# A change to a kernel

A Trainium2 kernel in raw Bass. Each change is traced through the code before it is run; then its result is given, and at the end why.

## The inputs

From the reference program:

~~~python
kernel_name = 'mk_xattn_ffn_d2_seqx_r8_8b6f01'
~~~

The reference program's inputs, by name, type and shape:

~~~text
x: float32 [4, 256, 512]
ctx_1024: float32 [4, 64, 128]
_lenS2: int32 [4]
mask_SxS2_ff0: float32 [256, 64]
L0_ffn_gate_q: int32 [1792, 512]
L0_ffn_gate_s: float32 [1792, 4]
L0_ffn_up_q: int32 [1792, 512]
L0_ffn_up_s: float32 [1792, 4]
L0_ffn_down_q: int32 [512, 1792]
L0_ffn_down_s: float32 [512, 14]
L1_xattn_L_sy: float32 [64, 64]
L1_xattn_L_gy_w: float32 [64, 128]
L1_xattn_L_gy_b: float32 [64]
L1_xattn_L_yy_w: float32 [512, 64]
L1_xattn_L_yy_b: float32 [512]
L1_xattn_L_ys: float32 [256, 512]
L1_xattn_L_ss: float32 [256, 64]
L1_xattn_L_gs_w: float32 [256, 128]
L1_xattn_L_gs_b: float32 [256]
L1_xattn_Wa_s: float32 [64, 64]
L1_xattn_Wa_h: float32 [64, 128]
L1_xattn_ba: float32 [64]
L1_xattn_conv_w: float32 [10, 1, 101]
L1_xattn_Wa_f: float32 [64, 10]
L1_xattn_va: float32 [64]
L1_ffn_gate_w: float32 [16, 512]
L1_ffn_u: float32 [896, 512]
L1_ffn_g: float32 [896, 512]
L1_ffn_d: float32 [512, 896]
~~~

## The kernel

This version passes the check below. Parts that the changes do not touch are left out, as marked.

~~~python
from contextlib import ExitStack
import numpy as np
import concourse.bass as bass
from concourse import mybir
ALU = mybir.AluOpType
ACT = mybir.ActivationFunctionType
F32 = mybir.dt.float32
F16 = mybir.dt.float16
BF16 = mybir.dt.bfloat16
I32 = mybir.dt.int32
U32 = mybir.dt.uint32
AX = mybir.AxisListType
P = 128
B, S, H = 4, 256, 512
T, D = 64, 128
NCH = 2
CL = S // NCH
KT = H // P
HEADS, HD = 32, 16
I0, IT0 = 1792, 14
NE, EI = 16, 56
I1, IT1 = NE * EI, NE * EI // P
WSCALE = 256.0
J = 64
KW = 101
FCH = 10
TH = T // 2
# ... lines 28 to 68 left out
def build(nc, a, out):
    with ExitStack() as ctx:
        def sb(name, shape, dt=F32):
            return ctx.enter_context(nc.sbuf_tensor(name, shape, dt))
# ... lines 73 to 75 left out
        xn = sb("xn", [P, 2, H])
        xT = sb("xT", [P, KT, B * CL])
# ... lines 78 to 80 left out
        vareps = sb("vareps", [P, 1])
# ... lines 82 to 89 left out
        wbig = sb("wbig", [P, 2 * KT * I0 + IT0 * H])
        sscale = sb("sscale", [P, 2, I0])
        interT = sb("interT", [P, IT0, B * CL])
        tanh_sb = sb("tanh_sb", [P, 2, 512])
        act_sb = sb("act_sb", [P, 2, 512])
# ... lines 95 to 98 left out
        ident = sb("ident", [P, P])
# ... lines 100 to 107 left out
        lsyT = sb("lsyT", [J, J])
# ... lines 109 to 125 left out
        hy = sb("hy", [P, 2, J])
# ... lines 127 to 147 left out
        ex = sb("ex", [P, 2, 8])
        rinv = sb("rinv", [P, 2, B])
# ... lines 150 to 153 left out
        sh = sb("sh", [J, B], F16)
        sl = sb("sl", [J, B], F16)
        qv = krep[:, 0, :, :].rearrange("p b t -> p (b t)").rearrange("p (i b t) -> p i b t", i=2, b=B)
        tfi = sb("tfi", [J, 8])
        xs = sb("xs", [J, 2, 12])
        ab = sb("ab", [J, 8])
# ... lines 160 to 171 stand in the diff
        shist = reuse[0:J, S * 8:S * 12].rearrange("p (l b) -> p l b", b=B)
        uT = reuse[0:J + 1, S * 12:S * 12 + B * CL].rearrange("p (b l) -> p b l", b=B)
        def in_tiles(ap, k):
            return ap.rearrange("p (k o) -> p k o", k=k)
        rin_free = rin[:].rearrange("p l b -> p (l b)").rearrange("p (g n) -> p g n", g=4)
        scores = [interT[:, 0:4, :], rin_free]
# ... lines 178 to 182 left out
        ahist2 = ahist.rearrange("p (i two) b -> p i two b", two=2)
        shist2 = shist.rearrange("p (i two) b -> p i two b", two=2)
        rin2 = rin[:].rearrange("p (i two) b -> p i two b", two=2)
        bank = [ctx.enter_context(nc.psum_tensor(f"bank{i}", [P, 512], F32)) for i in range(8)]
        nw = KT * I0
        words = wbig[:].bitcast(F16).rearrange("p (n two) -> p two n", two=2)
        wg, wu, wd = [[in_tiles(words[:, part, lo:hi], k) for part in (1, 0)]
                      for lo, hi, k in ((0, nw, KT), (nw, 2 * nw, KT), (2 * nw, 2 * nw + IT0 * H, IT0))]
# ... lines 191 to 202 stand in the diff
            product_ready high_ready low_ready low_odd xl_ready act_ready ih_ready gu_done th_done inter_done down_done x_added
            rec_done rin_ready
            vbd_zero setup_v setup_mm setup_ps setup_cp setup_a mask_ready scale_ready
# ... lines 206 to 212 stand in the diff
        x_in = [sem(f"s_x{i}") for i in range(2)]
        block = ctx.enter_context(nc.Block())
        SETUP = 25
        DPART = [(0, 3), (3, 6), (6, 9), (9, 12), (12, 14)]
        LAST = 8 + len(DPART) - 1
        STEPS = 10
        def weight_slice(n):
            if n < 8:
                lo, size = n * I0, I0
            else:
                i0, i1 = DPART[n - 8]
                lo, size = 2 * nw + i0 * H, (i1 - i0) * H
# ... lines 225 to 235 left out
        def chunk_steps(c, tile_steps):
            tiles = [tile_steps(c * B + b) for b in range(B)]
            for b in range(B):
                for j in range(STEPS):
                    if c == 0 and b > 0 and j < STEPS // 2:
                        continue
                    next(tiles[b])
                    yield
                    if c == 0 and b + 1 < B and j >= STEPS // 2:
                        next(tiles[b + 1])
                        yield
        @block.sync
        def _(sp):
# ... lines 249 to 283 left out
            for h in range(2):
                small_loads.append((ba2[h * J:(h + 1) * J, :], a["ba"]))
                small_loads.append((va2[h * J:(h + 1) * J, :], a["va"]))
                small_loads.append((wasT[:, h * J:(h + 1) * J], a["WasT"]))
                small_loads.append((lens2[h:h + 1, :], a["lens"].rearrange("b o -> o b")))
            assert len(small_loads) == SETUP
            for dst, src in small_loads:
                sp.dma_start(dst, src).then_inc(s["setup_in"], 16)
# ... lines 292 to 304 stand in the diff
        def _(pool):
            nc.gpsimd.memset(vbd[:], 0.0).then_inc(s["pchain"], 1)
            nc.gpsimd.memset(onesb[:], 1.0)
# ... lines 308 to 312 left out
            def rstd_of(n):
                pool.wait_ge(s["mv_ready"], n + 1)
                nc.gpsimd.tensor_scalar(vareps[:], mv[:, n % 2, 1:2], EPS, None, ALU.add).then_inc(s["vareps_ready"], 1)
                pool.wait_ge(s["vareps_ready"], n + 1)
                nc.gpsimd.tensor_tensor(rstd[:, n % 2, :], vareps[:], minus_half[:], ALU.pow).then_inc(s["rstd_ready"], 1)
            pool.wait_ge(s["attn_in"], 16 * 12)
            def low_part(n):
                product, _, high, low = weight_slice(n)
# ... lines 321 to 330 left out
            def attention(k):
# ... lines 332 to 340 left out
                for g in range(4):
# ... lines 342 to 344 left out
                    yield
                yield
            rstd_of(0)
            for _ in chunk_steps(0, attention):
                pass
# ... lines 350 to 357 stand in the diff
                            next(other, None)
# ... lines 359 to 365 stand in the diff
            nc.gpsimd.tensor_scalar(lssT[:, 0:J], lssT[:, 0:J], 0.5, None, ALU.mult)
            nc.gpsimd.tensor_scalar(lssT[:, 2 * J:4 * J], lssT[:, 2 * J:4 * J], 0.5, None, ALU.mult)
            nc.gpsimd.tensor_scalar(lsyT[:], lsyT[:], 0.5, None, ALU.mult)
            nc.gpsimd.tensor_scalar(wasT[:], wasT[:], 0.5, None, ALU.mult)
            nc.gpsimd.tensor_scalar(lgsT[:, J:2 * J], lgsT[:, J:2 * J], 2.0, None, ALU.mult).then_inc(s["scale_ready"], 1)
            nc.gpsimd.memset(xs[:], 0.0)
            nc.gpsimd.memset(s2[:], 0.0).then_inc(s["s_ready"], 1)
# ... lines 373 to 377 left out
            nc.gpsimd.memset(uT[J:J + 1, :, :], 1.0).then_inc(s["pchain"], 1)
            pool.wait_ge(s["pchain"], 4)
            nc.gpsimd.tensor_copy(vah[0:J, 0, :], va2[0:J, 0:1].broadcast_to([J, TH]))
            nc.gpsimd.tensor_copy(vae[0:J, 0, :], va2[0:J, 0:1].broadcast_to([J, B])).then_inc(s["pchain"], 1)
            pool.wait_ge(s["pchain"], 5)
            nc.gpsimd.tensor_copy(vah[J:P, 1, :], va2[J:P, 0:1].broadcast_to([J, TH]))
# ... lines 384 to 403 stand in the diff
            def link(ins):
                chain[0] += 1
                ins.then_inc(s["chain"], 1)
                dve.wait_ge(s["chain"], chain[0])
            def layernorm(n, k):
                if n >= 2:
                    dve.wait_ge(s["tr_done"], n - 1)
                q = n % 2
                link(nc.vector.bn_stats(stats[:, q, :], x_sb[:, k, :]))
                nc.vector.bn_aggr(mv[:, q, :], stats[:, q, :]).then_inc(s["mv_ready"], 1)
                dve.wait_ge(s["rstd_ready"], n + 1)
                nc.vector.tensor_scalar(xn[:, q, :], x_sb[:, k, :], mv[:, q, 0:1], rstd[:, q, 0:1],
                                        ALU.subtract, ALU.mult).then_inc(s["ln_ready"], 1)
            def dequantise(n):
                product, integers, _, _ = weight_slice(n)
# ... lines 419 to 421 left out
            def low_part(n):
                product, _, high, low = weight_slice(n)
# ... lines 424 to 429 left out
            def attention(k):
# ... lines 431 to 462 left out
                nc.vector.tensor_tensor(x_sb[:, k, :], x_sb[:, k, :], otmp, ALU.add).then_inc(s["attn_done"], 1)
                dve.wait_ge(s["attn_done"], k + 1)
                yield
            def swiglu(base, tiles, expert_weights, other=None):
                for it in range(tiles):
                    n = base + it
                    if other is not None:
                        for _ in range(3):
                            next(other, None)
                    dve.wait_ge(s["th_done"], n + 1)
                    q = n % 2
# ... lines 474 to 485 stand in the diff
                added[0] += 1
                nc.vector.scalar_tensor_tensor(x_sb[:, k, :], bk[:], scale, x_sb[:, k, :], ALU.mult, ALU.add).then_inc(s["x_added"], 1)
                dve.wait_ge(s["x_added"], added[0])
            dve.wait_ge(x_in[0], 16)
            layernorm(0, 0)
# ... lines 491 to 545 left out
            with dve.Fori(0, S // 2) as i:
                for par in range(2):
# ... lines 548 to 566 left out
                    nc.vector.tensor_tensor(by_half(ahn[:]), by_half(bank[7][:, 0:8]), norm, ALU.mult).then_inc(s["ahn_ready"], 1)
                    dve.wait_ge(s["prod_ready"], l + 1)
                    nc.vector.tensor_tensor(gat[:], g1[:], rs[:], ALU.add).then_inc(s["g_ready"], 1)
                    dve.wait_ge(s["ahn_ready"], l + 1)
                    spread(0).then_inc(s["q0_ready"], 1)
                    dve.wait_ge(s["kept"], l + 1)
                    spread(1).then_inc(s["q1_ready"], 1)
                    dve.wait_ge(s["tg_ready"], l + 1)
                    nc.vector.scalar_tensor_tensor(ab[:], tfi[:], 1.0, xs[:, par, 0:8], ALU.add, ALU.mult).then_inc(s["ab_ready"], 1)
                    dve.wait_ge(s["ab_ready"], l + 1)
                    nc.vector.scalar_tensor_tensor(xs[:, 1 - par, 0:4], ab[:, 0:4], 0.5, ab[:, 4:8], ALU.mult, ALU.add).then_inc(s["c_ready"], 1)
                    dve.wait_ge(s["tc_ready"], l + 1)
                    nc.vector.scalar_tensor_tensor(s2[:, 1 - par, :], xs[:, par, 8:12], 1.0, tc_sb[:], ALU.add, ALU.mult).then_inc(s["s_ready"], 1)
# ... lines 580 to 620 stand in the diff
                nc.scalar.activation(high, product, ACT.Copy).then_inc(s["high_ready"], 1)
            def attention(k):
                c, b = divmod(k, B)
                n = ln_of(k)
                act.wait_ge(s["tr_done"], n + 1)
                if b > 0:
                    act.wait_ge(s["score_done"], KT * k)
                nc.scalar.activation(xT_tile[c],
                                     attention_bank(k, 0, n)[:].rearrange("p (k t) -> p k t", k=KT), ACT.Copy).then_inc(s["xT_ready"], 1)
                yield
                sc = scores_of(k)
                for kt in range(KT):
                    act.wait_ge(s["sub_done"], k * KT + kt + 1)
                    nc.scalar.activation(sc[:, kt, :], sc[:, kt, :], ACT.Exp).then_inc(s["exp_done"], 1)
                    yield
                for g in range(4):
# ... lines 637 to 640 left out
                    nc.scalar.activation(pT[c][:, n % 2, :], attention_bank(k, 2, n)[:], ACT.Copy).then_inc(s["pt_copied"], 1)
                    for n in slices_at(k, g):
                        high_part(n)
                    yield
                yield
            def hidden_high(n, it):
# ... lines 647 to 653 stand in the diff
                        for _ in range(3):
# ... lines 655 to 667 stand in the diff
            def gates_input(c, b):
                k = c * B + b
                n = 4 * B + k
                act.wait_ge(s["tr_done"], n + 1)
                if k >= 2:
                    act.wait_ge(s["rec_done"], k - 1)
                nc.scalar.activation(xT_rec[k % 2], bank[n % 2][:].rearrange("p (k t) -> p k t", k=KT), ACT.Copy).then_inc(s["xT_ready"], 1)
                yield
                act.wait_ge(s["rec_done"], k + 1)
                for gp in range(2):
                    last = nc.scalar.activation(rin[:, c * CL:(c + 1) * CL, gp * B + b:gp * B + b + 1],
                                                bank[(6 if c == 0 else 2) + b % 2][:, gp * CL:(gp + 1) * CL].unsqueeze(2), ACT.Identity,
                                                bias=gbias[:, gp:gp + 1], scale=gscale[:, gp:gp + 1])
                last.then_inc(s["rin_ready"], 1)
                yield
            def between():
                for b in range(B):
                    yield from gates_input(0, b)
                act.wait_ge(s["setup_mm"], 1)
                act.wait_ge(s["setup_in"], 16 * SETUP)
                nc.scalar.activation(u_sb[:], bank[7][0:KW, 0:J], ACT.Copy)
                nc.scalar.activation(enc[:], bank[7][:, J:J + P], ACT.Identity, bias=ba2[:, 0:1])
                nc.scalar.activation(hy[:], bank[7][:, J + P:J + 2 * P].rearrange("p (h g) -> p h g", h=2), ACT.Copy)
                nc.scalar.activation(hg[:], bank[6][:].rearrange("p (h g) -> p h g", h=2), ACT.Copy).then_inc(s["setup_cp"], 1)
                yield
                act.wait_ge(s["setup_mm"], 2)
                nc.scalar.activation(uh[:], bank[6][:, 0:256].rearrange("p (h g) -> p h g", h=2), ACT.Copy).then_inc(s["setup_cp"], 1)
                yield
# ... lines 696 to 701 left out
            for gp in range(2):
                last = nc.scalar.activation(gbias[:, gp:gp + 1], gbias[:, gp:gp + 1], ACT.Copy, scale=gscale[:, gp:gp + 1])
# ... lines 704 to 709 left out
            with act.Fori(0, S // 2) as i:
                for par in range(2):
                    l = i * 2 + par
                    act.wait_ge(s["pre_done"], l + 1)
                    nc.scalar.activation(th_hi, bank[par][:, 0:P], ACT.Tanh).then_inc(s["th_s"], 1)
                    nc.scalar.activation(th, bank[par][:, 0:P], ACT.Tanh).then_inc(s["th_full"], 1)
                    act.wait_ge(s["et_done"], l + 1)
                    act.wait_ge(s["mx_ready"], l + 1)
                    nc.scalar.activation(eh[:], bank[3][:, 0:8], ACT.Exp, bias=nmx[:, 0:1]).then_inc(s["eh_ready"], 1)
                    nc.scalar.activation(ex[:, par, :], bank[3][:, 0:8], ACT.Exp, bias=nmx[:, 0:1]).then_inc(s["ex_ready"], 1)
                    act.wait_ge(s["g_ready"], l + 1)
                    nc.scalar.activation(xs[:, par, 4:12], gat[J:P, :], ACT.Tanh, scale=0.5)
                    nc.scalar.activation(tfi[:], gat[0:J, :], ACT.Tanh, scale=0.5).then_inc(s["tg_ready"], 1)
# ... lines 723 to 746 stand in the diff
            def transposes(n):
                pe.wait_ge(s["ln_ready"], n + 1)
                if n >= 2:
                    pe.wait_ge(s["xT_ready"], n - 1)
                for kt in range(KT):
                    last = nc.tensor.transpose(bank[n % 2][:, kt * P:(kt + 1) * P], xn[:, n % 2, kt * P:(kt + 1) * P], ident[:])
                last.then_inc(s["tr_done"], 1)
            def attention(k):
                c, b = divmod(k, B)
                n_ln = ln_of(k)
                pe.wait_ge(s["ln_ready"], n_ln + 1)
                if n_ln >= 2:
                    pe.wait_ge(s["xT_ready"], n_ln - 1)
                for kt in range(KT):
                    last = nc.tensor.transpose(attention_bank(k, 0, n_ln)[:, kt * P:(kt + 1) * P], xn[:, n_ln % 2, kt * P:(kt + 1) * P], ident[:])
# ... lines 762 to 773 left out
                for g in range(5):
                    if g < 4:
# ... lines 776 to 781 left out
                        for j in range(4):
                            last = nc.tensor.transpose(attention_bank(k, 2, n)[:, j * P:(j + 1) * P], sc[:, g, j * P:(j + 1) * P], ident[:])
                        last.then_inc(s["pt_done"], 1)
                    if g >= 1:
# ... lines 786 to 789 left out
                        for j in range(4):
                            p = 4 * (g - 1) + j
                            last = mm(bank[6 + p // 8][:, (p % 8) * 34:(p % 8) * 34 + 34], pT[c][:, n % 2, j * P:(j + 1) * P],
# ... lines 793 to 823 stand in the diff
                transposes(n)
            def gates_input(c, b):
                k = c * B + b
                transposes(4 * B + k)
                yield
                pe.wait_ge(s["xT_ready"], 4 * B + k + 1)
                if c == 0 and b == 0:
                    pe.wait_ge(s["rec_in"], 48)
                    pe.wait_ge(s["x_added"], B)
                if b >= 2:
                    pe.wait_ge(s["rin_ready"], k - 1)
                for gp in range(2):
                    for kt in range(KT):
                        last = mm(bank[(6 if c == 0 else 2) + b % 2][:, gp * CL:(gp + 1) * CL], lys[:, kt, gp * P:(gp + 1) * P],
# ... lines 838 to 840 left out
            def between():
                for b in range(B):
                    yield from gates_input(0, b)
                pe.wait_ge(s["setup_in"], 16 * SETUP)
                pe.wait_ge(s["scale_ready"], 1)
                pe.wait_ge(s["rin_ready"], B)
                mm(bank[7][0:KW, 0:J], convw[:], wafT[:], start=True, stop=True)
                for h in range(2):
                    mm(bank[7][h * J:(h + 1) * J, J:J + P], wahT[:], ctxT[:, h, :], start=True, stop=True)
                    mm(bank[7][:, J + P + h * J:J + P + (h + 1) * J], ctxT[:, h, :], lgyT[:], start=True, stop=True)
                    last = mm(bank[6][:, h * 256:(h + 1) * 256], ctxT[:, h, :], lgsT[:], start=True, stop=True)
                last.then_inc(s["setup_mm"], 1)
                yield
                pe.wait_ge(s["setup_cp"], 1)
                for hi in range(2):
                    for ho in range(2):
# ... lines 857 to 883 stand in the diff
                input_transposes(B + b, b)
# ... lines 885 to 906 stand in the diff
            pe.wait_ge(s["part_ready"], 4)
            pe.wait_ge(s["hist_done"], 4)
            def masks():
                mm(bank[2][:, 0:T], bsel[:], maskb[:], start=True, stop=False, skip_group_check=True)
                mm(bank[3][:, 0:8], etl[:], etr[:], start=True, stop=False, skip_group_check=True)
# ... lines 912 to 916 left out
            with pe.Fori(0, S // 2) as i:
                for par in range(2):
# ... lines 919 to 923 left out
                    for gp in range(2):
                        for j, st in ((0, sh), (1, sh), (2, sh), (0, sl), (1, sl)):
                            last = mm(bank[6][:, 4 * gp:4 * gp + 4], lss3[:, j, gp * P:(gp + 1) * P], st[:],
# ... lines 927 to 941 left out
                    def gates(parts, e, first, final):
                        for gp in range(2):
                            for j in parts:
                                for h in range(2):
                                    ins = mm(bank[4][:, 4 * gp:4 * gp + 4], hg3[:, j, h, gp * P:(gp + 1) * P], e[:, 4 * h:4 * h + 4],
# ... lines 947 to 952 left out
                    for h in range(2):
                        last = mm(bank[5][:, 8:12], onesb[:], el[:, 4 * h:4 * h + 4], start=False, stop=True, skip_group_check=True)
                    last.then_inc(s["sum_done"], 1)
# ... lines 956 to 958 left out
                    mm(bank[7][:, 0:8], fwd[:, 0, :], el[:], start=False, stop=True).then_inc(s["ah_done"], 1)
                    masks()
                    context_part(1 - par)
                    for h in range(2):
                        pe.wait_ge(s[f"q{h}_ready"], l + 1)
                        mm(bank[1 - par][:, 0:P], uh[:, h, :], qv[:, h, :, :], start=False, stop=False, skip_group_check=True)
            pe.wait_ge(s["hist_done"], S + 4)
# ... lines 966 to 1000 stand in the diff
    i = {k: np.asarray(v) for k, v in inputs.items()}
    ctx = i["ctx_1024"]
    perm = np.concatenate([np.arange(q * J, (q + 1) * J) for q in (1, 2, 0, 3)])
# ... lines 1004 to 1028 left out
~~~

## The check

Each version is built for the chip and then run in the instruction-level simulator with its race detector on. The run must end, and the outputs must be finite and agree with the reference within bounds. A version can fail by a data race, a semaphore race, a deadlock, NaN or inf, wrong values, a read of memory that it has not written, or a refusal by the build. The simulator fills memory that was never written with NaN and refuses most reads of bytes that still belong to an earlier tile. The race detector takes semaphore waits and drains, with what follows from them, as order. Queue order serves between TensorE's matmuls and transposes, except in the row-tile case below; on another engine it does not order a compute instruction's write after an earlier compute instruction's read, whatever the distance. It also counts as data races, when nothing orders them, two engines on one PSUM bank and 32-partition quadrant, reads included; two matmuls from different row tiles of one tiling mode into one bank and quadrant; and two Pool instructions in which different Q7 cores both read or both write the same 16 partitions, the cores being counted from each operand's start partition. A wait on an engine's compute instruction covers its earlier compute instructions. Most reads of SBUF or PSUM bytes last written under another tensor's name are refused, padding included.

## Change 1, to the kernel above

~~~diff
--- before.py
+++ after.py
@@ -160,12 +160,6 @@
         tc_sb = sb("tc_sb", [J, B])
         s2 = sb("s2", [J, 2, B])
         gwT = sb("gwT", [P, KT, NE])
-        probs = sb("probs", [P, 2, NE])
-        top8 = sb("top8", [P, 2, 8])
-        idx8 = sb("idx8", [P, 2, 8], U32)
-        idxf = sb("idxf", [P, 2, 2])
-        small = sb("small", [P, 2, 4])
-        wsel = sb("wsel", [P, 2, 2, NE])
         iota = sb("iota", [P, NE])
         reuse = sscale[:].rearrange("p a b -> p (a b)")
         ahist = reuse[:, 0:S * 8].rearrange("p (l b) -> p l b", b=8)
@@ -191,12 +185,37 @@
         x_part = [in_tiles(xT[:].rearrange("p k t -> p (k t)").bitcast(F16)[:, i * KT * B * CL:(i + 1) * KT * B * CL], KT) for i in range(2)]
         i_part = [in_tiles(interT[:].rearrange("p k t -> p (k t)").bitcast(F16)[:, i * IT0 * B * CL:(i + 1) * IT0 * B * CL], IT0) for i in range(2)]
         m1 = KT * I1
-        w1g = wbig[:, 0:m1].rearrange("p (k o) -> p k o", k=KT)
-        w1u = wbig[:, m1:2 * m1].rearrange("p (k o) -> p k o", k=KT)
-        w1d = wbig[:, 2 * m1:2 * m1 + IT1 * H].rearrange("p (k o) -> p k o", k=IT1)
-        lyy = wbig[0:J + 1, 3 * m1 + I1:3 * m1 + I1 + H]
-        expert = wbig[0:NE, 3 * m1:3 * m1 + I1]
-        wT = wbig[0:NE, 3 * m1 + I1 + H:3 * m1 + I1 + H + B * CL]
+        w1_places = ((0, m1, KT), (m1, 2 * m1, KT), (2 * m1, 3 * m1, IT1))
+        w1_float = [in_tiles(wbig[:, lo:hi], k) for lo, hi, k in w1_places]
+        w1g, w1u, w1d = [[in_tiles(words[:, part, lo:hi], k) for part in (1, 0)] for lo, hi, k in w1_places]
+        place = [3 * m1]
+        def behind(n, rows=P):
+            place[0] += n
+            return wbig[0:rows, place[0] - n:place[0]]
+        expert = behind(I1, NE)
+        lyy = behind(H, J + 1)
+        wT = [behind(B * CL, NE) for c in range(NCH)]
+        x1_part = []
+        for c in range(NCH):
+            both = behind(KT * B * CL).bitcast(F16)
+            x1_part.append([in_tiles(both[:, i * KT * B * CL:(i + 1) * KT * B * CL], KT) for i in range(2)])
+        lg = behind(B * NE).rearrange("p (b e) -> p b e", b=B)
+        probs = behind(B * NE).rearrange("p (b e) -> p b e", b=B)
+        top8 = behind(B * 8).rearrange("p (b e) -> p b e", b=B)
+        idx8 = behind(B * 8).bitcast(U32).rearrange("p (b e) -> p b e", b=B)
+        idxf = behind(B * 2).rearrange("p (b e) -> p b e", b=B)
+        lmax = behind(B).unsqueeze(2)
+        tsum = behind(B).unsqueeze(2)
+        trec = behind(B).unsqueeze(2)
+        wsel = behind(2 * B * NE).rearrange("p (j b e) -> p j b e", j=2, b=B)
+        SPLIT0 = 16
+        PIECE = 3 * m1 // (S // 2 - SPLIT0)
+        assert PIECE * (S // 2 - SPLIT0) == 3 * m1
+        piece_scaled = behind(PIECE)
+        wscale = behind(1)
+        piece_float = wbig[:, 0:3 * m1].rearrange("p (i n) -> p i n", n=PIECE)
+        piece_part = [words[:, part, 0:3 * m1].rearrange("p (i n) -> p i n", n=PIECE) for part in (1, 0)]
+        assert place[0] <= 2 * nw + IT0 * H
         names = """vareps_ready mv_ready rstd_ready x_in attn_in w0_in sc_in rec_in setup_in w1_in fin_in out_done
             gdeq_in ln_ready tr_done xT_ready chain pchain achain
             kbd_ready score_done score_read sub_done exp_done pt_done pt_copied av_part attn_done
@@ -206,7 +225,7 @@
             pre_done th_s th_full th_lo_ready eb_done et_done mx_ready eh_ready ex_ready el_ready sum_done ah_done hg_done rinv_ready ahn_ready
             prod_ready g_ready q0_ready q1_ready kept tg_ready ab_ready c_ready tc_ready s_ready sh_ready sl_ready sp_done
             hist_done part_ready
-            y_done u_ready yy_done lg_done lgx_ready pe_exp wsel_ready wt_done wT_ready""".split()
+            split_scaled split_high split_done y_done u_ready yy_done lg_done lgx_ready pe_exp wsel_ready wt_done wT_ready""".split()
         s = {n: sem("s_" + n) for n in names}
         w_sc = [sem(f"s_scl{i}") for i in range(4)]
         w_in = [sem(f"s_w{i}") for i in range(9)]
@@ -292,13 +311,13 @@
             for dst, src in ((bgy[:], a["bgy"]), (gwT[:], a["gwT"].rearrange("(k p) e -> p k e", p=P)), (iota[:], a["c_iota"])):
                 sp.dma_start(dst, src).then_inc(s["fin_in"], 16)
             sp.wait_ge(s["down_done"], 2 * B)
-            for dst, src in ((w1g, a["g1T"]), (w1u, a["u1T"]), (w1d, a["d1T"])):
+            for dst, src in zip(w1_float, (a["g1T"], a["u1T"], a["d1T"])):
                 sp.dma_start(dst, src.rearrange("(k p) o -> p k o", p=P)).then_inc(s["w1_in"], 16)
             for dst, src in ((expert, a["c_expert"]), (lyy[0:J, :], a["LyyT"]), (lyy[J:J + 1, :], a["byy"])):
                 sp.dma_start(dst, src).then_inc(s["w1_in"], 16)
             for k in range(NCH * B):
                 c, b = divmod(k, B)
-                sp.wait_ge(s["x_added"], 2 * B + 2 * B * c + B + b + 1)
+                sp.wait_ge(s["x_added"], 4 * B + k + 1)
                 sp.dma_start(out[b, c * CL:(c + 1) * CL, :], x_sb[:, k, :]).then_inc(s["out_done"], 16)
             sp.wait_ge(s["out_done"], 16 * NCH * B)
         @block.gpsimd
@@ -350,8 +369,8 @@
             for j in range(B, 2 * B):
                 rstd_of(j)
             low_part(LAST)
-            def hidden_low(base, other=None):
-                for it in range(IT0):
+            def hidden_low(base, tiles, other=None):
+                for it in range(tiles):
                     n = base + it
                     if other is not None:
                         for _ in range(6 if it == 0 else 3):
@@ -359,7 +378,7 @@
                     pool.wait_ge(s["ih_ready"], n + 1)
                     nc.gpsimd.tensor_tensor(i_part[1][:, it, :], act_sb[:, n % 2, :], i_part[0][:, it, :], ALU.subtract).then_inc(s["inter_done"], 1)
             rstd_of(2 * B)
-            hidden_low(0, chunk_steps(1, attention))
+            hidden_low(0, IT0, chunk_steps(1, attention))
             for j in range(3 * B, 5 * B):
                 rstd_of(j)
             pool.wait_ge(s["setup_in"], 16 * SETUP)
@@ -384,20 +403,52 @@
             nc.gpsimd.tensor_copy(vae[J:P, 1, :], va2[J:P, 0:1].broadcast_to([J, B])).then_inc(s["setup_v"], 1)
             pool.wait_ge(s["setup_v"], 1)
             nc.gpsimd.tensor_copy(identb[:], ident[:]).then_inc(s["hist_done"], 4)
-            hidden_low(IT0)
+            hidden_low(IT0, IT0)
             for j in range(5 * B, 6 * B):
                 rstd_of(j)
-            with pool.Fori(0, S // 2) as i:
+            def keep(i, par):
+                l = i * 2 + par
+                pool.wait_ge(s["s_ready"], l + 1)
+                nc.gpsimd.tensor_copy(shist2[:, bass.ds(i, 1), par, :], s2[:, par:par + 1, :]).then_inc(s["kept"], 1)
+                pool.wait_ge(s["rinv_ready"], l + 1)
+                nc.gpsimd.tensor_tensor(ahist2[:, bass.ds(i, 1), par, :].rearrange("p one (o b) -> p (one o) b", o=2),
+                                        ex[:, par, :].rearrange("p (o b) -> p o b", o=2),
+                                        rinv[:, par:par + 1, :].broadcast_to([P, 2, B]), ALU.mult).then_inc(s["hist_done"], 1)
+            with pool.Fori(0, SPLIT0) as i:
                 for par in range(2):
-                    l = i * 2 + par
-                    pool.wait_ge(s["s_ready"], l + 1)
-                    nc.gpsimd.tensor_copy(shist2[:, bass.ds(i, 1), par, :], s2[:, par:par + 1, :]).then_inc(s["kept"], 1)
-                    pool.wait_ge(s["rinv_ready"], l + 1)
-                    nc.gpsimd.tensor_tensor(ahist2[:, bass.ds(i, 1), par, :].rearrange("p one (o b) -> p (one o) b", o=2),
-                                            ex[:, par, :].rearrange("p (o b) -> p o b", o=2),
-                                            rinv[:, par:par + 1, :].broadcast_to([P, 2, B]), ALU.mult).then_inc(s["hist_done"], 1)
-            for n in range(6 * B, 8 * B):
-                rstd_of(n)
+                    keep(i, par)
+            pool.wait_ge(s["w1_in"], 96)
+            nc.gpsimd.memset(wscale, WSCALE).then_inc(s["split_scaled"], 1)
+            nc.gpsimd.memset(piece_scaled, 0.0).then_inc(s["split_done"], 1)
+            pool.wait_ge(s["split_scaled"], 1)
+            with pool.Fori(SPLIT0, S // 2) as i:
+                keep(i, 0)
+                piece = i - SPLIT0
+                pool.wait_ge(s["split_done"], piece + 1)
+                nc.gpsimd.tensor_tensor(piece_scaled.unsqueeze(1), piece_float[:, bass.ds(piece, 1), :],
+                                        wscale.unsqueeze(2).broadcast_to([P, 1, PIECE]), ALU.mult).then_inc(s["split_scaled"], 1)
+                pool.wait_ge(s["split_scaled"], piece + 2)
+                nc.gpsimd.tensor_copy(piece_part[0][:, bass.ds(piece, 1), :], piece_scaled.unsqueeze(1)).then_inc(s["split_high"], 1)
+                keep(i, 1)
+                pool.wait_ge(s["split_high"], piece + 1)
+                nc.gpsimd.tensor_tensor(piece_part[1][:, bass.ds(piece, 1), :], piece_scaled.unsqueeze(1),
+                                        piece_part[0][:, bass.ds(piece, 1), :], ALU.subtract).then_inc(s["split_done"], 1)
+            def prelude(c):
+                yield
+                for b in range(B):
+                    rstd_of(6 * B + c * B + b)
+                    yield
+                for b in range(B):
+                    cols = slice(b * CL, (b + 1) * CL)
+                    pool.wait_ge(s["xT_ready"], 6 * B + c * B + b + 1)
+                    nc.gpsimd.tensor_tensor(x1_part[c][1][:, :, cols], xT[:, :, cols], x1_part[c][0][:, :, cols], ALU.subtract).then_inc(s["xl_ready"], 1)
+                    yield
+                yield
+                yield
+            for _ in prelude(0):
+                pass
+            hidden_low(2 * IT0, IT1, prelude(1))
+            hidden_low(2 * IT0 + IT1, IT1)
         @block.vector
         def _(dve):
             chain = [0]
@@ -474,12 +525,12 @@
                     if n >= 2:
                         dve.wait_ge(s["inter_done"], n - 1)
                     link(nc.vector.scalar_tensor_tensor(act_sb[:, q, :], tanh_sb[:, q, :], 1.0, bank[2 + q][:], ALU.add, ALU.mult))
+                    scaled = nc.vector.scalar_tensor_tensor(act_sb[:, q, :], act_sb[:, q, :], 0.5 / WSCALE ** 2, bank[4 + q][:], ALU.mult, ALU.mult)
                     if expert_weights:
-                        link(nc.vector.scalar_tensor_tensor(act_sb[:, q, :], act_sb[:, q, :], 0.5, bank[4 + q][:], ALU.mult, ALU.mult))
-                        nc.vector.tensor_tensor(interT[:, it, :], act_sb[:, q, :], bank[q][:], ALU.mult).then_inc(s["inter_done"], 1)
+                        link(scaled)
+                        nc.vector.tensor_tensor(act_sb[:, q, :], act_sb[:, q, :], bank[q][:], ALU.mult).then_inc(s["act_ready"], 1)
                     else:
-                        nc.vector.scalar_tensor_tensor(act_sb[:, q, :], act_sb[:, q, :], 0.5 / WSCALE ** 2, bank[4 + q][:],
-                                                       ALU.mult, ALU.mult).then_inc(s["act_ready"], 1)
+                        scaled.then_inc(s["act_ready"], 1)
             added = [0]
             def add_residual(k, bk, ready, count, scale=1.0):
                 dve.wait_ge(ready, count)
@@ -580,41 +631,54 @@
                     nc.vector.scalar_tensor_tensor(sh[:], xs[:, par, 8:12], 1.0, tc_sb[:], ALU.add, ALU.mult).then_inc(s["sh_ready"], 1)
                     dve.wait_ge(s["sh_ready"], l + 1)
                     nc.vector.tensor_tensor(sl[:], s2[:, 1 - par, :], sh[:], ALU.subtract).then_inc(s["sl_ready"], 1)
+            def prelude(c):
+                yield
+                for b in range(B):
+                    k = c * B + b
+                    add_residual(k, bank[6 + (b + 1) % 2], s["yy_done"], k + 1)
+                    layernorm(6 * B + k, k)
+                    yield
+                for b in range(B):
+                    yield
+                dve.wait_ge(s["lg_done"], c + 1)
+                logits = bank[7][:, 0:B * NE].rearrange("p (b e) -> p b e", b=B)
+                link(nc.vector.tensor_reduce(lmax, logits, AX.X, ALU.max))
+                nc.vector.tensor_tensor(lg, logits, lmax.broadcast_to([P, B, NE]), ALU.subtract).then_inc(s["lgx_ready"], 1)
+                dve.wait_ge(s["pe_exp"], c + 1)
+                for b in range(B):
+                    ins = nc.vector.max(top8[:, b, :], probs[:, b, :])
+                link(ins)
+                nc.vector.tensor_tensor(tsum, top8[:, :, 0:1], top8[:, :, 1:2], ALU.add)
+                for b in range(B):
+                    ins = nc.vector.max_index(idx8[:, b, :], top8[:, b, :], probs[:, b, :])
+                link(ins)
+                nc.vector.reciprocal(trec, tsum)
+                link(nc.vector.tensor_copy(idxf, idx8[:, :, 0:2]))
+                nc.vector.tensor_tensor(top8[:, :, 0:2], top8[:, :, 0:2], trec.broadcast_to([P, B, 2]), ALU.mult)
+                if c > 0:
+                    dve.wait_ge(s["wt_done"], c)
+                for j in range(2):
+                    ins = nc.vector.tensor_tensor(wsel[:, j], iota[:].unsqueeze(1).broadcast_to([P, B, NE]),
+                                                  idxf[:, :, j:j + 1].broadcast_to([P, B, NE]), ALU.is_equal)
+                link(ins)
+                for j in range(2):
+                    ins = nc.vector.tensor_tensor(wsel[:, j], wsel[:, j], top8[:, :, j:j + 1].broadcast_to([P, B, NE]), ALU.mult)
+                link(ins)
+                nc.vector.tensor_tensor(wsel[:, 0], wsel[:, 0], wsel[:, 1], ALU.add).then_inc(s["wsel_ready"], 1)
+                yield
+                yield
+            for _ in prelude(0):
+                pass
             for c in range(NCH):
+                swiglu(2 * IT0 + c * IT1, IT1, True, prelude(1) if c == 0 else None)
                 for b in range(B):
                     k = c * B + b
-                    add_residual(k, bank[6 + b % 2], s["yy_done"], k + 1)
-                    layernorm(24 + k, k)
-                for b in range(B):
-                    k = c * B + b
-                    q = k % 2
-                    dve.wait_ge(s["lg_done"], k + 1)
-                    link(nc.vector.tensor_reduce(small[:, q, 0:1], bank[2 + q][:, 0:NE], AX.X, ALU.max, negate=True))
-                    nc.vector.tensor_copy(small[:, q, 1:2], small[:, q, 0:1]).then_inc(s["lgx_ready"], 1)
-                    dve.wait_ge(s["pe_exp"], k + 1)
-                    link(nc.vector.max(top8[:, q, :], probs[:, q, :]))
-                    nc.vector.tensor_scalar(small[:, q, 2:3], top8[:, q, 0:1], top8[:, q, 1:2], None, ALU.add)
-                    link(nc.vector.max_index(idx8[:, q, :], top8[:, q, :], probs[:, q, :]))
-                    link(nc.vector.reciprocal(small[:, q, 3:4], small[:, q, 2:3]))
-                    link(nc.vector.tensor_copy(idxf[:, q, :], idx8[:, q, 0:2]))
-                    link(nc.vector.tensor_scalar(top8[:, q, 0:2], top8[:, q, 0:2], small[:, q, 3:4], None, ALU.mult))
-                    for j in range(2):
-                        ins = nc.vector.tensor_scalar(wsel[:, q, j, :], iota[:], idxf[:, q, j:j + 1], top8[:, q, j:j + 1], ALU.is_equal, ALU.mult)
-                    link(ins)
-                    if k >= 2:
-                        dve.wait_ge(s["wt_done"], k - 1)
-                    link(nc.vector.tensor_tensor(wsel[:, q, 0, :], wsel[:, q, 0, :], wsel[:, q, 1, :], ALU.add))
-                    nc.vector.tensor_copy(small[:, q, 2:3], small[:, q, 3:4]).then_inc(s["wsel_ready"], 1)
-                swiglu(2 * IT0 + c * IT1, IT1, True)
-                for b in range(B):
-                    k = c * B + b
-                    add_residual(k, bank[6 + b % 2], s["down_done"], 2 * B + k + 1)
+                    add_residual(k, bank[6 + b % 2], s["down_done"], 2 * B + k + 1, 1 / WSCALE)
         @block.scalar
         def _(act):
             def copy_xT(n, b):
                 act.wait_ge(s["tr_done"], n + 1)
-                dst = x_part[0] if n // B in (1, 3) else xT
-                nc.scalar.activation(dst[:, :, b * CL:(b + 1) * CL], bank[n % 2][:].rearrange("p (k t) -> p k t", k=KT), ACT.Copy).then_inc(s["xT_ready"], 1)
+                nc.scalar.activation(x_part[0][:, :, b * CL:(b + 1) * CL], bank[n % 2][:].rearrange("p (k t) -> p k t", k=KT), ACT.Copy).then_inc(s["xT_ready"], 1)
             def high_part(n):
                 product, _, high, _ = weight_slice(n)
                 act.wait_ge(s["product_ready"], n + 1)
@@ -647,7 +711,6 @@
                 act.wait_ge(s["act_ready"], n + 1)
                 nc.scalar.activation(i_part[0][:, it, :], act_sb[:, n % 2, :], ACT.Copy).then_inc(s["ih_ready"], 1)
             def tanh_gate(base, tiles, other=None):
-                first = tiles == IT0
                 for it in range(tiles):
                     n = base + it
                     if other is not None:
@@ -655,13 +718,11 @@
                             next(other, None)
                     act.wait_ge(s["gu_done"], n + 1)
                     if n >= 2:
-                        act.wait_ge(s["act_ready"] if n < 2 * IT0 else s["inter_done"], n - 1)
-                    nc.scalar.activation(tanh_sb[:, n % 2, :], bank[2 + n % 2][:], ACT.Tanh,
-                                         scale=0.5 / WSCALE if first else 0.5).then_inc(s["th_done"], 1)
-                    if first and it > 0:
+                        act.wait_ge(s["act_ready"], n - 1)
+                    nc.scalar.activation(tanh_sb[:, n % 2, :], bank[2 + n % 2][:], ACT.Tanh, scale=0.5 / WSCALE).then_inc(s["th_done"], 1)
+                    if it > 0:
                         hidden_high(n - 1, it - 1)
-                if first:
-                    hidden_high(base + tiles - 1, tiles - 1)
+                hidden_high(base + tiles - 1, tiles - 1)
             for _ in chunk_steps(0, attention):
                 pass
             high_part(LAST)
@@ -723,24 +784,33 @@
                     act.wait_ge(s["c_ready"], l + 1)
                     nc.scalar.activation(tc_sb[:], xs[:, 1 - par, 0:4], ACT.Tanh, scale=0.5).then_inc(s["tc_ready"], 1)
             act.wait_ge(s["fin_in"], 48)
-            for c in range(NCH):
+            def prelude(c):
                 act.wait_ge(s["y_done"], c + 1)
                 if c > 0:
                     act.wait_ge(s["yy_done"], B * c)
-                nc.scalar.activation(uT[0:J, :, :], bank[4][0:J, :].rearrange("p (l b) -> p b l", b=B),
+                nc.scalar.activation(uT[0:J, :, :], bank[6][0:J, :].rearrange("p (l b) -> p b l", b=B),
                                      ACT.Tanh, bias=bgy[:, 0:1]).then_inc(s["u_ready"], 1)
-                for b in range(B):
-                    if c > 0 and b == 0:
-                        act.wait_ge(s["gu_done"], 2 * IT0 + c * IT1)
-                    copy_xT(24 + B * c + b, b)
-                for b in range(B):
-                    k = c * B + b
-                    q = k % 2
-                    act.wait_ge(s["lgx_ready"], k + 1)
-                    nc.scalar.activation(probs[:, q, :], bank[2 + q][:, 0:NE], ACT.Exp, bias=small[:, q, 1:2]).then_inc(s["pe_exp"], 1)
-                    act.wait_ge(s["wt_done"], k + 1)
-                    nc.scalar.activation(wT[:, b * CL:(b + 1) * CL], bank[4 + q][0:NE, 0:CL], ACT.Copy).then_inc(s["wT_ready"], 1)
-                tanh_gate(2 * IT0 + c * IT1, IT1)
+                yield
+                for b in range(B):
+                    yield
+                if c > 0:
+                    act.wait_ge(s["lg_done"], c)
+                for b in range(B):
+                    act.wait_ge(s["tr_done"], 6 * B + c * B + b + 1)
+                    for dst in (xT, x1_part[c][0]):
+                        last = nc.scalar.activation(dst[:, :, b * CL:(b + 1) * CL], bank[6 + (b + 1) % 2][:].rearrange("p (k t) -> p k t", k=KT), ACT.Copy)
+                    last.then_inc(s["xT_ready"], 1)
+                    yield
+                act.wait_ge(s["lgx_ready"], c + 1)
+                nc.scalar.activation(probs, lg, ACT.Exp).then_inc(s["pe_exp"], 1)
+                yield
+                act.wait_ge(s["wt_done"], c + 1)
+                nc.scalar.activation(wT[c], bank[6][0:NE, :], ACT.Copy).then_inc(s["wT_ready"], 1)
+                yield
+            for _ in prelude(0):
+                pass
+            for c in range(NCH):
+                tanh_gate(2 * IT0 + c * IT1, IT1, prelude(1) if c == 0 else None)
         @block.tensor
         def _(pe):
             mm = nc.tensor.matmul
@@ -793,31 +863,34 @@
                                       vbd[:, b, p // 2, :], start=True, stop=True)
                         last.then_inc(s["av_part"], 1)
                     yield
-            def first_gate_up(base, other=None):
-                for it in range(IT0):
+            def gate_up(base, tiles, g, u, x, weights=None, other=None):
+                for it in range(tiles):
                     n = base + it
                     if n >= 2:
                         pe.wait_ge(s["act_ready"], n - 1)
-                    for w, bk in ((wg, bank[2 + n % 2]), (wu, bank[4 + n % 2])):
+                    if weights is not None:
+                        mm(bank[n % 2][:], expert[:, it * P:(it + 1) * P], weights, start=True, stop=True)
+                    for w, bk in ((g, bank[2 + n % 2]), (u, bank[4 + n % 2])):
                         for kt in range(KT):
                             for wi, xi in ((0, 0), (1, 0), (0, 1)):
-                                last = mm(bk[:], w[wi][:, kt, it * P:(it + 1) * P], x_part[xi][:, kt, :],
+                                last = mm(bk[:], w[wi][:, kt, it * P:(it + 1) * P], x[xi][:, kt, :],
                                           start=(kt == 0 and wi + xi == 0), stop=(kt == KT - 1 and xi == 1))
-                            if other is not None and (w is wg and kt in (0, 3) or w is wu and kt == 1):
+                            if other is not None and (w is g and kt in (0, 3) or w is u and kt == 1):
                                 next(other, None)
                     last.then_inc(s["gu_done"], 1)
-            def first_down(c, after):
+            def down(inter, tiles, w, added, after=None):
                 for b in range(B):
                     if b == 0:
-                        pe.wait_ge(s["inter_done"], (c + 1) * IT0)
-                    if b >= 2:
-                        pe.wait_ge(s["x_added"], c * B + b - 1)
-                    for it in range(IT0):
+                        pe.wait_ge(s["inter_done"], inter)
+                    if added > 0 or b >= 2:
+                        pe.wait_ge(s["x_added"], added + b - 1)
+                    for it in range(tiles):
                         for ii, wi in ((0, 0), (0, 1), (1, 0)):
-                            last = mm(bank[6 + b % 2][:], i_part[ii][:, it, b * CL:(b + 1) * CL], wd[wi][:, it, :],
-                                      start=(it == 0 and ii + wi == 0), stop=(it == IT0 - 1 and ii == 1))
+                            last = mm(bank[6 + b % 2][:], i_part[ii][:, it, b * CL:(b + 1) * CL], w[wi][:, it, :],
+                                      start=(it == 0 and ii + wi == 0), stop=(it == tiles - 1 and ii == 1))
                     last.then_inc(s["down_done"], 1)
-                    after(b)
+                    if after is not None:
+                        after(b)
             def input_transposes(n, b):
                 if b >= 2:
                     pe.wait_ge(s["xl_ready"], B * (n // B // 2) + b - 1)
@@ -857,27 +930,6 @@
                         last = mm(bank[6][:, hi * P + ho * J:hi * P + ho * J + J], ker[:, hi - ho + 1, :], u_sb[:], start=True, stop=True)
                 last.then_inc(s["setup_mm"], 1)
                 yield
-            def gate_up(base, tiles, g, u, weights):
-                for it in range(tiles):
-                    n = base + it
-                    if n >= 2:
-                        pe.wait_ge(s["inter_done"], n - 1)
-                    if weights:
-                        mm(bank[n % 2][:], expert[:, it * P:(it + 1) * P], wT[:], start=True, stop=True)
-                    for w, bk in ((g, bank[2 + n % 2]), (u, bank[4 + n % 2])):
-                        for kt in range(KT):
-                            last = mm(bk[:], w[:, kt, it * P:(it + 1) * P], xT[:, kt, :], start=(kt == 0), stop=(kt == KT - 1))
-                    last.then_inc(s["gu_done"], 1)
-            def down(base_inter, tiles, w, base_add):
-                for b in range(B):
-                    if b == 0:
-                        pe.wait_ge(s["inter_done"], base_inter + tiles)
-                    if b >= 2:
-                        pe.wait_ge(s["x_added"], base_add + b - 1)
-                    for it in range(tiles):
-                        last = mm(bank[6 + b % 2][:], interT[:, it, b * CL:(b + 1) * CL], w[:, it, :], start=(it == 0), stop=(it == tiles - 1))
-                    last.then_inc(s["down_done"], 1)
-            pe.wait_ge(s["attn_in"], 16 * 12)
             for _ in chunk_steps(0, attention):
                 pass
             for b in range(B):
@@ -885,22 +937,22 @@
             pe.wait_ge(s["low_ready"], 4)
             pe.wait_ge(s["low_odd"], 4)
             pe.wait_ge(s["xl_ready"], B)
-            first_gate_up(0, chunk_steps(1, attention))
+            gate_up(0, IT0, wg, wu, x_part, other=chunk_steps(1, attention))
             pe.wait_ge(s["low_ready"], 7)
             pe.wait_ge(s["low_odd"], 6)
             def next_input(b):
                 if b < 2:
                     for j in (2 * b, 2 * b + 1):
                         input_transposes(3 * B + j, j)
-            first_down(0, next_input)
+            down(IT0, IT0, wd, 0, next_input)
             pe.wait_ge(s["xl_ready"], 2 * B)
-            first_gate_up(IT0, between())
+            gate_up(IT0, IT0, wg, wu, x_part, other=between())
             pe.wait_ge(s["setup_cp"], 2)
             def last_gates(b):
                 for j in ([b - 1] if b >= 1 else []) + ([b] if b == B - 1 else []):
                     for _ in gates_input(1, j):
                         pass
-            first_down(1, last_gates)
+            down(2 * IT0, IT0, wd, B, last_gates)
             pe.wait_ge(s["setup_v"], 1)
             pe.wait_ge(s["mask_ready"], 1)
             pe.wait_ge(s["rin_ready"], 2 * B)
@@ -966,35 +1018,50 @@
             pe.wait_ge(s["kept"], S)
             pe.wait_ge(s["fin_in"], 48)
             pe.wait_ge(s["w1_in"], 96)
+            def prelude(c):
+                for h in range(2):
+                    mm(bank[6][0:J, :], hy[:, h, :], ahist[:, c * CL:(c + 1) * CL, 4 * h:4 * h + 4], start=(h == 0), stop=False)
+                mm(bank[6][0:J, :], lsyT[:], shist[:, c * CL:(c + 1) * CL, :], start=False, stop=True).then_inc(s["y_done"], 1)
+                yield
+                pe.wait_ge(s["u_ready"], c + 1)
+                before = (2 + c) * B
+                for b in range(B):
+                    if b >= 2:
+                        pe.wait_ge(s["x_added"], before + b - 1)
+                    mm(bank[6 + (b + 1) % 2][:], uT[:, b, :], lyy, start=True, stop=True).then_inc(s["yy_done"], 1)
+                    yield
+                for b in range(B):
+                    n = 6 * B + c * B + b
+                    pe.wait_ge(s["ln_ready"], n + 1)
+                    if b < 2:
+                        pe.wait_ge(s["x_added"], before + 3 + b)
+                    else:
+                        pe.wait_ge(s["xT_ready"], n - 1)
+                    for kt in range(KT):
+                        last = nc.tensor.transpose(bank[6 + (b + 1) % 2][:, kt * P:(kt + 1) * P], xn[:, n % 2, kt * P:(kt + 1) * P], ident[:])
+                    last.then_inc(s["tr_done"], 1)
+                    yield
+                pe.wait_ge(s["xT_ready"], 6 * B + (c + 1) * B)
+                for b in range(B):
+                    for kt in range(KT):
+                        last = mm(bank[7][:, b * NE:(b + 1) * NE], xT[:, kt, b * CL:(b + 1) * CL], gwT[:, kt, :], start=(kt == 0), stop=(kt == KT - 1))
+                last.then_inc(s["lg_done"], 1)
+                yield
+                pe.wait_ge(s["wsel_ready"], c + 1)
+                for b in range(B):
+                    last = nc.tensor.transpose(bank[6][0:NE, b * CL:(b + 1) * CL], wsel[:, 0, b, :], ident[:])
+                last.then_inc(s["wt_done"], 1)
+                yield
+            for _ in prelude(0):
+                pass
+            pe.wait_ge(s["split_done"], S // 2 - SPLIT0 + 1)
             for c in range(NCH):
-                for h in range(2):
-                    mm(bank[4][0:J, :], hy[:, h, :], ahist[:, c * CL:(c + 1) * CL, 4 * h:4 * h + 4], start=(h == 0), stop=False)
-                mm(bank[4][0:J, :], lsyT[:], shist[:, c * CL:(c + 1) * CL, :], start=False, stop=True).then_inc(s["y_done"], 1)
-                pe.wait_ge(s["u_ready"], c + 1)
-                for b in range(B):
-                    k = c * B + b
-                    pe.wait_ge(s["x_added"], 2 * B + 2 * B * c + max(b - 1, 0))
-                    mm(bank[6 + b % 2][:], uT[:, b, :], lyy[:], start=True, stop=True).then_inc(s["yy_done"], 1)
-                for b in range(B):
-                    transposes(24 + c * B + b)
-                pe.wait_ge(s["xT_ready"], 24 + c * B + B)
-                for b in range(B + 1):
-                    k = c * B + b
-                    if b < B:
-                        if k >= 2:
-                            pe.wait_ge(s["pe_exp"], k - 1)
-                        for kt in range(KT):
-                            last = mm(bank[2 + k % 2][:, 0:NE], xT[:, kt, b * CL:(b + 1) * CL], gwT[:, kt, :], start=(kt == 0), stop=(kt == KT - 1))
-                        last.then_inc(s["lg_done"], 1)
-                    if b >= 1:
-                        k -= 1
-                        pe.wait_ge(s["wsel_ready"], k + 1)
-                        if k >= 2:
-                            pe.wait_ge(s["wT_ready"], k - 1)
-                        nc.tensor.transpose(bank[4 + k % 2][0:NE, 0:P], wsel[:, k % 2, 0, :], ident[:]).then_inc(s["wt_done"], 1)
-                pe.wait_ge(s["wT_ready"], c * B + B)
-                gate_up(2 * IT0 + c * IT1, IT1, w1g, w1u, True)
-                down(2 * IT0 + c * IT1, IT1, w1d, 2 * B + 2 * B * c + B)
+                pe.wait_ge(s["wT_ready"], c + 1)
+                pe.wait_ge(s["xl_ready"], (3 + c) * B)
+                gate_up(2 * IT0 + c * IT1, IT1, w1g, w1u, x1_part[c], wT[c], prelude(1) if c == 0 else None)
+                if c == 0:
+                    pe.wait_ge(s["wT_ready"], 2)
+                down(2 * IT0 + (c + 1) * IT1, IT1, w1d, (4 + c) * B)
 def kernel(**inputs):
     import concourse.bacc as bacc
     from concourse.bass_utils import run_bass_kernel_spmd
~~~

### Trace

1. Hunks in order.
 - Separate `probs`, `top8`, `idx8`, `idxf`, `small`, `wsel` go.
 - Views of `wbig` replace them, and the expert weights become high/low F16 views `w1g/w1u/w1d`. New: `x1_part`, `lg`, `piece_scaled`, `wscale`, two `wT`.
 - Semaphores `split_scaled`, `split_high`, `split_done`.
 - SP: float destinations; output wait becomes `4 * B + k + 1`.
 - Pool: `hidden_low` takes tiles; the recurrence loop is split at 16; a splitter and `prelude`.
 - DVE: `swiglu` expert path into `act_sb`; batched routing; residual scale.
 - ACT: `copy_xT` always to `x_part[0]`; `tanh_gate` uniform; `prelude`.
 - PE: common `gate_up` and `down`, the `attn_in` wait removed, `prelude` on banks 6 and 7.

2. Layout. `m1` = 4·896 = 3584, `3*m1` = 10752. expert ends at 11648, lyy 12160, wT 13184, x1_part 17280, lg 17344, probs 17408, top8 17440, idx8 17472, idxf 17480, three of 4 words 17492, wsel 17620, piece_scaled 17716, wscale 17717. `wbig` has 14336 + 7168 = 21504 words, so the assert holds. PIECE = 10752/112 = 96 exactly. The w1d part is 7·512 = 3584 = m1.

3. Does anything older still use those bytes? PE read `wd` and `wu` there. SP waits `down_done` 8 before loading; Pool waits `w1_in` 96 before its memsets; ACT and DVE write only behind PE signals issued later than those matmuls. All bytes stay under the one name `wbig`.

4. Splitter. Setup gives split_scaled 1 and split_done 1. Piece 0 (i=16): wait split_done 1, multiply, split_scaled 2; wait `piece + 2` = 2; the high copy overwrites half-words of the float words just read, ordered by that wait; split_high 1; subtract, split_done 2. Piece 56: waits 57, 58, 57. Piece 111: split_done ends at 113, and PE waits `S // 2 - SPLIT0 + 1` = 113. Rewriting `piece_scaled` follows the wait on the previous subtract. The high part is half 1, as in `for part in (1, 0)`. F16 starts are element-aligned in SBUF, which the Trainium skill's SBUF page allows. All Pool operands here start at partition 0, so core k keeps its own partitions.

5. Could Pool stall the recurrence? `w1_in` 96 needs only `down_done` 8, reached before the loop. `keep` runs 32 + 224 = 256 times, so hist_done reaches 260 = S+4. Overwriting `ex` or `s2` depends on `kept`, whose wait covers Pool's earlier reads.

6. Removed PE wait on `attn_in`: is `ident` still ordered? PE first waits `ln_ready` 1. DVE increments it after `rstd_ready` 1, and Pool calls `rstd_of(0)` after `pool.wait_ge(s["attn_in"], 16 * 12)`. The order follows from the waits.

7. Banks 6 and 7 at prelude(0). The last loop trip makes PE wait q0_ready and q1_ready = S. DVE's printed `gat` and `ahn` operations precede those, and the printed later DVE ones touch no PSUM. The reads in lines 548-566 come earlier in DVE's order too. So y into bank 6 is ordered.

8. Prelude bank use. yy b goes to banks 7,6,7,6. b=1 into bank 6 follows u_ready. b=2 waits x_added before+1, b=3 before+2; transposes b=0 before+3, b=1 before+4, b=2,3 xT_ready n-1. `before` is 8 then 12; x_added stands at 8 after two dense downs and 12 after prelude(0). DVE reads `bank[6 + (b + 1) % 2]`, matching. Logits in bank 7 follow xT_ready of all four; wT in bank 6 likewise. The four groups in one bank run one after another, so clearing bits harms no finished sum.

9. Generator lengths: PE 1+4+4+1+1 = 11 yields; ACT 1+4+4+1+1; DVE 1+4+4+2; Pool 1+4+4+2. PE offers 21 nexts, ACT and DVE 21, Pool 24. All preludes finish.

10. Deadlock trial, prelude(1), n from 28. PE trip 0 does y, yy0, yy1; DVE trip 0 adds 4 and 5; ACT trip 0 writes uT. PE trip 1 does yy2, yy3, tr28, needing x_added 15. DVE trip 1 adds 6 first, then layernorm(30) waits tr_done 29: available. It adds 7 and layernorm(31) waits tr_done 30, which is PE step 7 in trip 2. Can PE get there? Trip 2 needs `act_ready` 29, made by DVE trip 0. It passes, and x_added 16 is already made. PE step 9 needs xT_ready 30, ACT's step 7 at trip 2, reachable after th_done 30.

11. Pool takes six steps before hidden_low tile 28: mv_ready 32 and xT_ready 29. DVE first needs inter_done 29 at n=30, after its step 5, and ACT's step 6 is at its trip 1. No cycle. Trip 3: PE logits, ACT exp, DVE wsel, PE transposes, ACT wT, each at step 10 or 11 and ahead of its own gu_done or th_done wait.

12. Is `xT` overwritten too soon in prelude(1)? ACT waits lg_done 1 for PE's reads. Pool's prelude(0) reads: PE waited xl_ready 12 = (3+0)·4 before gate_up, and tr_done 29 comes after that. `x1_part` is doubled by chunk. xl_ready reaches 16 for c=1.

13. Routing on DVE. The reduce is linked before the subtract; max linked; tsum unlinked, but the following `link(ins)` on max_index covers it before reciprocal; trec is covered by the idxf link; the top8 scaling by the first wsel link. Rewriting wsel waits `wt_done` c, lg and probs by pe_exp and lgx_ready. Only one input is in PSUM. DVE's read of `iota` follows fin_in through PE's lg_done.

14. Arithmetic. Gate and up carry 256 each; tanh scale 0.5/256, product 0.5/256², times bank[q], down by 256, residual 1/256. The values are right. PSUM q is reused after act_ready n-1, tanh_sb likewise, and act_sb after inter_done n-1.

15. down. inter = 14, 28, 35, 42. For added=16, b=0 waits 15 and b=1 16, both met; wT_ready 2 protects bank 6, and wsel_ready 2 bank 7. b=2 waits 17. For added=20, b=0 waits 19, the add of chunk 0's b=2, same bank 6; b=1 waits 20. Output: residual k of the experts is add 17+k = `4 * B + k + 1`.

16. i_part for chunk 1: ACT writes after act_ready 36, which follows gu_done from PE behind down of chunk 0. uT is rewritten after yy_done 4.

17. Nothing is left open in the printed lines. The riskiest new access is ACT rewriting `xT` in prelude(1) against Pool's subtraction, closed by `pe.wait_ge(s["xl_ready"], (3 + c) * B)` ahead of tr_done. Remaining doubt lies in the builder accepting register expressions such as `i - SPLIT0` and bitcasts of slices. The forecast is a pass.

Verdict before the run: it passes the check (chance of passing: 83 in 100).

### Result

The version passed the check.

## Why change 1 passed

A near version failed with a data race:

~~~text
RaceCondition: Single-core race (core 0)
READ(vareps) without proper synchronization with prior op WRITE(vareps) which is Pool instruction #1031, but this READ is only synchronized with Pool instructions through #1028.
Prior Instruction I-618 :  PL TensorScalarPtr wait:S[s_mv_ready]>=25 out=[dt.float32@vareps_set:[[1, 128], [1, 1]]] in=[dt.float32@mv_set+1:[[4, 128], [1, 1]], 0.00001] op0=AluOpType.add reverse0=False op1=AluOpType.bypass reverse1=False apply_transpose=False is_tensor_scalar_addr=False is_scalar_tensor_tensor=False is_tensor_tensor_scan=False negate_second_output=False  update:S[s_vareps_ready]++1
[cut]
~~~

From that version to this one:

~~~diff
--- before.py
+++ after.py
@@ -450,6 +450,4 @@
             hidden_low(2 * IT0, IT1, prelude(1))
             hidden_low(2 * IT0 + IT1, IT1)
-            for n in range(6 * B, 8 * B):
-                rstd_of(n)
         @block.vector
         def _(dve):
~~~

The risk lies in `rstd_of(n)`, whose waits are absolute counts. It writes `vareps`, increments `vareps_ready`, and waits for `n + 1` before the `pow` reads `vareps`. That wait covers the write only if call n makes increment n + 1, so each n must run once and in order.

In the passing version `prelude(c)` alone calls `rstd_of(6 * B + c * B + b)`, giving 24 to 27 and then 28 to 31. The increments bring the count to 25 up to 32, each matched by its own wait.

The near version kept `for n in range(6 * B, 8 * B): rstd_of(n)` behind the last `hidden_low`. Its first call waits for `s_mv_ready` >= 25, as I-618 shows. By then the count is already 32 if the partly unprinted earlier calls made theirs. The wait for `vareps_ready` 25 is therefore met by old increments and says nothing of write #1031. The unnamed reader, likely the `pow`, is ordered only through #1028.

The rule comes from the check and the message: a wait orders only the work needed to reach its count. The Trainium skill's GPSIMD page warns of stale reads when a different core wrote the partitions. Here both operands start at partition 0, so each core reads its own. Harm on a chip was not run.

The trace in hindsight. The forecast was right. Recounting agrees on 17717 of 21504 words, 96 words per piece, `split_done` 113, `hist_done` 260, 11 prelude yields against 21 or 24 calls, and the `x_added` counts. Steps 8, 10 to 12 and 15 carry the pass. Step 11 follows the moved `rstd_of` calls for deadlock only. No step checks that `vareps_ready` still matches n + 1 after the move, which is the near version's fault. Step 6 assumes that `attn_in` covers `ident`, a load in left-out lines, and step 7 leans on left-out DVE lines. The pass settles for the simulator the doubt in step 17 about `i - SPLIT0` and the bitcasts.

To carry over. When calls to a helper that waits for an absolute count n + 1 are moved into a new generator, check that the old loop is gone and that each n still runs exactly once, in order. A repeated n finds its count already passed, so its wait orders nothing.
